# A change to a kernel

A Trainium2 kernel in raw Bass for eight cores. Each change is traced through the code before it is run; then its result is given, and at the end why.

## The inputs

From the reference program:

~~~python
kernel_name = 'mk_seq_postln_d1_jaxref_1024_321f17'
~~~

The reference program's inputs, by name, type and shape, before any split over the cores:

~~~text
L0_attn_hidden_states: float32 [8, 4096, 1024]
L0_attn_scaling: float32 [64]
L0_attn_qkv_w: float32 [1536, 1024]
L0_attn_qkv_b: float32 [1536]
L0_attn_o_w: float32 [1024, 1024]
L0_attn_o_b: float32 [1024]
L0_ffn_gate_w: float32 [1024, 8]
L0_ffn_gate_bias: float32 [8]
L0_ffn_w_gate: float32 [8, 1024, 512]
L0_ffn_w_up: float32 [8, 1024, 512]
L0_ffn_w_down: float32 [8, 512, 1024]
L0_ffn_sw_gate: float32 [1024, 1024]
L0_ffn_sw_up: float32 [1024, 1024]
L0_ffn_sw_down: float32 [1024, 1024]
~~~

## The kernel

This version passes the check below. Parts that the changes do not touch are left out, as marked.

~~~python
import math
import numpy as np
import concourse.bass as bass
import concourse.mybir as mybir
from concourse.bass_utils import run_bass_kernel_spmd
F32 = mybir.dt.float32
BF16 = mybir.dt.bfloat16
I32 = mybir.dt.int32
AF = mybir.ActivationFunctionType
ALU = mybir.AluOpType
AX = mybir.AxisListType
R_SOFTPLUS_0 = 1.442695041
NEG_C = -60.0
LN_EPS = 1e-5
ROUTED_SCALE = 2.5
RSQRT_SEED = 0x5F3759DF
S, D, H, KVH, DH = 4096, 1024, 16, 4, 64
E, I, SHI = 8, 512, 1024
QC = 512
NT = QC // 128
KT = S // 128
DI = D // 128
NQ = H // 2
N_QC = S // QC
NSUB = S // 128
IC = I // 128
SIC = SHI // 128
G = N_QC * NQ * KT
PER = NQ * KT
BT = 512
NBLK = 23
VW = KVH * 65
SIDE_FROM = 4
SIDE_RATE = 1.4
A_ORDER = [1, 2, 3, 4, 5, 6, 0, 7]
class Own:
    def __init__(self, nc, eng, name):
        self.eng = eng
        self.sem = nc.alloc_semaphore(name)
        self.n = 0
    def mark(self, instr):
        instr.then_inc(self.sem, 1)
        self.n += 1
        return self.n
    def settle(self):
        if self.n:
            self.eng.wait_ge(self.sem, self.n)
class Side:
    def __init__(self, post, query):
        self.post, self.query = post, query
        self.main = self.q = None
        self.within = False
        self.due = []
    def advance(self):
        if self.q is not None:
            if next(self.q):
                self.q = None
        elif self.due and not self.within:
            self.q = self.query(self.due.pop(0))
            next(self.q)
        elif self.main is not None:
            end = next(self.main, None)
            if end is None:
                self.main = None
            else:
                self.within = not end
    def group(self, n):
        rel = n % PER
        if n % KT == 8 and n // KT + 1 < G // KT:
            self.due.append(n // KT + 1)
        if rel == SIDE_FROM and n >= PER:
            assert self.main is None
            self.main = self.post(n // PER - 1)
        if rel >= SIDE_FROM:
            for _ in range(int((rel - SIDE_FROM + 1) * SIDE_RATE) - int((rel - SIDE_FROM) * SIDE_RATE)):
                self.advance()
    def last(self):
        assert self.main is None and not self.due
        self.main = self.post(N_QC - 1)
        while self.main is not None:
            self.advance()
class Tiles:
    def __init__(self):
        self.n = 0
    def next(self):
        self.n += 1
        return self.n - 1
def view(t, off, dims):
    a = t.ap()
    return bass.AP(a.tensor, off, [[a.ap[0][0], a.ap[0][1]]] + dims)
def build_program():
    nc = bass.Bass("TRN2", target_bir_lowering=False)
    sy, pe, vc, sc, gp = nc.sync, nc.tensor, nc.vector, nc.scalar, nc.gpsimd
    x_h = nc.dram_tensor("x", [S, D], F32, kind="ExternalInput").ap()
    wqkv_h = nc.dram_tensor("wqkv", [D, 1536], F32, kind="ExternalInput").ap()
    bqkv_h = nc.dram_tensor("bqkv", [1536], F32, kind="ExternalInput").ap()
    scal_h = nc.dram_tensor("scaling", [DH], F32, kind="ExternalInput").ap()
    wo_h = nc.dram_tensor("wo", [D, D], F32, kind="ExternalInput").ap()
    bo_h = nc.dram_tensor("bo", [D], F32, kind="ExternalInput").ap()
    wgate_h = nc.dram_tensor("wgate", [D, E], F32, kind="ExternalInput").ap()
    bgate_h = nc.dram_tensor("bgate", [E], F32, kind="ExternalInput").ap()
    wg_h = nc.dram_tensor("wg", [E, D, I], F32, kind="ExternalInput").ap()
    wu_h = nc.dram_tensor("wu", [E, D, I], F32, kind="ExternalInput").ap()
    wd_h = nc.dram_tensor("wd", [E, I, D], F32, kind="ExternalInput").ap()
    swg_h = nc.dram_tensor("swg", [D, SHI], F32, kind="ExternalInput").ap()
    swu_h = nc.dram_tensor("swu", [D, SHI], F32, kind="ExternalInput").ap()
    swd_h = nc.dram_tensor("swd", [SHI, D], F32, kind="ExternalInput").ap()
    out_h = nc.dram_tensor("out", [S, D], F32, kind="ExternalOutput").ap()
    xt_h = nc.dram_tensor("xt", [N_QC, 128, DI * QC], BF16, kind="Internal").ap()
    r_h = nc.dram_tensor("r2", [S, D], F32, kind="Internal").ap()
    xg_h = nc.dram_tensor("xg", [E * S, D], BF16, kind="Internal").ap()
    ewb_h = nc.dram_tensor("ewb", [E * 3 * 128, 4096], BF16, kind="Internal").ap()
    y_h = nc.dram_tensor("y", [NBLK * BT, D], F32, kind="Internal").ap()
    def sb(name, cols, dt):
        return nc.alloc_sbuf_tensor(name, [128, cols], dt)
    KTb = sb("KTb", 2 * S, BF16)
    V = sb("V", KT * VW, BF16)
    wq = sb("wq", DI * D, BF16)
    xq = sb("xq", DI * QC, BF16)
    QT = sb("QT", NQ * QC, BF16)
    P = sb("P", 4 * 2 * QC, BF16)
    attnT = sb("attnT", NT * D, BF16)
    aF = sb("aF", DI * QC, BF16)
    wo = sb("wo_b", DI * D, BF16)
    swg = sb("swg_b", DI * SHI, BF16)
    swu = sb("swu_b", DI * SHI, BF16)
    swd = sb("swd_b", SIC * D, BF16)
    r1 = sb("r1", NT * D, F32)
    x1b = sb("x1b", NT * D, BF16)
    hb = sb("hb", SIC * QC, BF16)
    th = sb("th", 2 * QC, F32)
    boB = sb("boB", D, F32)
    vbB = sb("vbB", KVH * DH, F32)
    wgb = sb("wgb", DI * E, BF16)
    identb = sb("identb", 128, BF16)
    trib = sb("trib", 128, BF16)
    onesb = sb("onesb", 128, BF16)
    zeros = sb("zeros", D, BF16)
    bgB = sb("bgB", E, F32)
    scal64 = nc.alloc_sbuf_tensor("scal64", [64, 4], F32)
    scale128 = sb("scale128", 1, F32)
    bq = sb("bq", 10, F32)
    beff = sb("beff", NQ, F32)
    low8 = sb("low8", 64, F32)
    inc8 = sb("inc8", 64, F32)
# ... lines 146 to 162 left out
    MK = sb("MK", NSUB * 16, F32)
    W = sb("W", NSUB * 2, F32)
    RW = sb("RW", NSUB * 2, F32)
    prod = sb("prod", 512, F32)
    den = sb("den", 4, F32)
    ridx = sb("ridx", NSUB * 2, I32)
    pidx = sb("pidx", NSUB * 2, I32)
    blk = sb("blk", 24 * 8, F32)
    blk2 = sb("blk2", 24 * 4, F32)
    bbx = sb("bbx", 16, F32)
    xidx = sb("xidx", 24, I32)
    widx = sb("widx", 72, I32)
    psS = nc.alloc_psum_tensor("psS", [128, 2048], F32)
    psO = nc.alloc_psum_tensor("psO", [128, 1024], F32)
    psX = nc.alloc_psum_tensor("psX", [128, 1024], F32)
    psXb = psX.bitcast(BF16)
    ewt = [[KTb[:, 0:4096], KTb[:, 4096:8192], V[:, 0:4096]], [wq[:, 0:4096], wq[:, 4096:8192], QT[:, 0:4096]]]
    xrow = [xq[:, 0:4096], V[:, 4096:8192]]
    xT = [P, aF]
    ystage = [swg.bitcast(F32), swu.bitcast(F32)]
    yrow = [swd.bitcast(F32), wo.bitcast(F32)]
    at32, xb32 = attnT.bitcast(F32), x1b.bitcast(F32)
    rrow = [r1[:, j * D:(j + 1) * D] for j in range(4)]
    rrow += [at32[:, 0:D], at32[:, D:2 * D], xb32[:, 0:D], xb32[:, D:2 * D]]
    NR = len(rrow)
    v_own = Own(nc, vc, "v_own")
    a_own = Own(nc, sc, "a_own")
    g_own = Own(nc, gp, "g_own")
    sem = nc.alloc_semaphore
    small_in = sem("small_in")
    masks = sem("masks_made")
    consts = sem("consts_made")
    sp_in, sp_out = sem("softplus_in"), sem("softplus_out")
    wkv_in, wq_in, wo_in, sw_in = sem("wkv_in"), sem("wq_in"), sem("wo_in"), sem("sw_in")
    xa_in = [sem(f"xa_in{s}") for s in range(4)]
    xa_cast = sem("xa_cast")
    x_done = sem("side_done")
    x_free = [sem(f"side_free{b}") for b in range(2)]
    kv_done = sem("kv_done")
    k_put, v_put = sem("k_put"), sem("v_put")
    xt_out = [sem(f"xt_out{i}") for i in range(2)]
    xq_in = sem("xq_in")
    scores, probs, pv, merged = sem("scores"), sem("probs"), sem("pv"), sem("merged")
    r1_in = [sem(f"r1_in{j}") for j in range(4)]
    r_out = [sem(f"r_out{j}") for j in range(4)]
    x1b_made = sem("x1b_made")
    th_made = sem("th_made")
    sel_made = sem("sel_made")
    rows_made = sem("rows_made")
    rows_out = sem("rows_out")
    blank = sem("rows_blank")
    ew_out = sem("ew_out")
    table = sem("table_made")
# ... lines 216 to 231 left out
    qtile = {}
    turned = {}
    downs = {}
    def bank(k):
        return psX[:, (k % 2) * 512:(k % 2 + 1) * 512]
    def bankb(k):
        return psXb[:, (k % 2) * 1024:(k % 2 + 1) * 1024]
    def seen(eng, k):
        eng.wait_ge(x_free[k % 2], k // 2 + 1)
    def tensor_program():
        tiles = Tiles()
        def take():
            k = tiles.next()
            if k >= 2:
                pe.wait_ge(x_free[k % 2], k // 2)
            return k
        pe.wait_ge(consts, 1)
        pe.wait_ge(wkv_in, 16)
        for i, c in enumerate(A_ORDER):
            buf = xq if i % 2 == 0 else aF
            for s in range(NT):
                k = take()
                pe.wait_ge(xa_cast, 4 * i + s + 1)
                for di in range(DI):
                    mm = pe.transpose(bankb(k)[:, di * 128:(di + 1) * 128],
                                      x1b[:, s * D + di * 128:s * D + (di + 1) * 128], identb[:])
                mm.then_inc(x_done, 1)
                turned["a", i, s] = k
            seen(pe, turned["a", i, 2])
            seen(pe, turned["a", i, 3])
            for kk in range(2):
                if i:
                    pe.wait_ge(k_put, 2 * (i - 1) + kk + 1)
                for di in range(DI):
                    mm = pe.matmul(psS[:, kk * 512:(kk + 1) * 512],
                                   hb[:, di * 512 + kk * 128:di * 512 + (kk + 1) * 128],
                                   buf[:, di * QC:(di + 1) * QC], start=(di == 0), stop=(di == DI - 1))
                mm.then_inc(kv_done, 1)
            for s in range(NT):
                if i and s % 2 == 0:
                    pe.wait_ge(v_put, 2 * (i - 1) + s // 2 + 1)
                for di in range(DI):
                    mm = pe.matmul(psS[:, 1024 + s * 256:1024 + (s + 1) * 256],
                                   buf[:, di * QC + s * 128:di * QC + (s + 1) * 128],
                                   hb[:, di * 512 + 256:(di + 1) * 512], start=(di == 0), stop=(di == DI - 1))
                if s % 2 == 1:
                    mm.then_inc(kv_done, 1)
        def pe_query(g):
            c, p = divmod(g, NQ)
            k = take()
            if p == 0 and c:
                pe.wait_ge(xq_in, 16 * c)
            for di in range(DI):
                mm = pe.matmul(bank(k), wq[:, di * D + p * 128:di * D + (p + 1) * 128],
                               xq[:, di * QC:(di + 1) * QC], start=(di == 0), stop=(di == DI - 1))
                if di < DI - 1:
                    yield False
# ... lines 289 to 291 left out
        def pe_post(c):
            pe.wait_ge(merged, NQ * (c + 1))
            tk = []
            for j in range(NT):
# ... lines 296 to 306 left out
            for j in range(NT):
                seen(pe, tk[j])
                for m in range(2):
                    k = take()
                    for di in range(DI):
                        mm = pe.matmul(bank(k), aF[:, di * QC + j * 128:di * QC + (j + 1) * 128],
                                       wo[:, di * D + m * 512:di * D + (m + 1) * 512],
                                       start=(di == 0), stop=(di == DI - 1))
# ... lines 315 to 335 left out
            for j in range(NT):
                seen(pe, tk[j])
                for di in range(DI):
                    mm = pe.matmul(bank(k)[:, j * E:(j + 1) * E], aF[:, di * QC + j * 128:di * QC + (j + 1) * 128],
                                   wgb[:, di * E:(di + 1) * E], start=(di == 0), stop=(di == DI - 1))
                if j < NT - 1:
# ... lines 342 to 345 left out
            for ic in range(SIC):
                for w in (swg, swu):
                    k = take()
                    for di in range(DI):
                        mm = pe.matmul(bank(k), w[:, di * SHI + ic * 128:di * SHI + (ic + 1) * 128],
                                       aF[:, di * QC:(di + 1) * QC], start=(di == 0), stop=(di == DI - 1))
                        if di < DI - 1:
                            yield False
# ... lines 354 to 370 left out
            for j in range(NT):
                for m in range(2):
                    k = take()
                    if j == 0 and m == 0:
                        seen(pe, hk[SIC - 2])
                    for ic in range(SIC):
# ... lines 377 to 385 left out
                    yield True
        pe.wait_ge(wq_in, 16)
        for _ in pe_query(0):
            pass
        pe.wait_ge(k_put, 2 * N_QC)
        pe.wait_ge(v_put, 2 * N_QC)
        side = Side(pe_post, pe_query)
        def pv_tile(m):
            g, kt = divmod(m, KT)
            slot = (m % 4) * 2 * QC
            for hd in range(2):
                gv = 2 * ((g % NQ) // 4) + hd
                for qt in range(NT):
                    mm = pe.matmul(psO[:, hd * 512 + qt * 65:hd * 512 + (qt + 1) * 65],
                                   P[:, slot + hd * QC + qt * 128:slot + hd * QC + (qt + 1) * 128],
                                   V[:, kt * VW + gv * 65:kt * VW + (gv + 1) * 65],
                                   start=(kt == 0 and qt == 0), stop=(kt == KT - 1), skip_group_check=True)
            return mm
        for n in range(G + 2):
            if n < G:
                g, kt = divmod(n, KT)
                p = g % NQ
                so = (n % 2) * 1024
                kc = (p // 4) * S + kt * 128
                if kt == 0:
                    seen(pe, qtile[g])
                if n >= 2:
                    pe.wait_ge(probs, n - 1)
                pe.matmul(psS[:, so:so + QC], KTb[0:64, kc:kc + 128], QT[0:64, p * QC:(p + 1) * QC],
                          start=True, stop=True, tile_position=(0, 0))
                pe.matmul(psS[:, so + QC:so + 2 * QC], KTb[64:128, kc:kc + 128], QT[64:128, p * QC:(p + 1) * QC],
                          start=True, stop=True, tile_position=(64, 0)).then_inc(scores, 1)
                side.group(n)
            else:
                pe.wait_ge(probs, n - 1)
            m = n - 2
            if m >= 0 and m % KT:
                if m % KT == 1:
                    if m // KT:
                        pe.wait_ge(merged, m // KT)
                    pv_tile(m - 1)
                mm = pv_tile(m)
                if m % KT == KT - 1:
                    mm.then_inc(pv, 1)
        side.last()
        def turn(b):
            pe.wait_ge(xr_in[b % 2], 16 * (b // 2 + 1))
            for j in range(NT):
                t = NT * b + j
                if t >= 2:
                    pe.wait_ge(xt_put[t % 2], t // 2)
                else:
                    seen(pe, tiles.n - 2 + (tiles.n + t) % 2)
                for di in range(DI):
                    mm = pe.transpose(bankb(t)[:, di * 128:(di + 1) * 128],
                                      xrow[b % 2][:, j * D + di * 128:j * D + (di + 1) * 128], identb[:])
                mm.then_inc(t_done, 1)
        turn(0)
        for b in range(NBLK):
# ... lines 445 to 447 left out
            for ic in range(IC):
                n = IC * b + ic
                for w, put, done in ((0, sg_made, g_done), (1, h_made, u_done)):
                    if n >= 2:
                        pe.wait_ge(put, n - 1)
                    for di in range(DI):
                        mm = pe.matmul(psS[:, (n % 2) * 1024 + w * 512:(n % 2) * 1024 + (w + 1) * 512],
                                       ewt[b % 2][w][:, di * I + ic * 128:di * I + (ic + 1) * 128],
                                       xT[b % 2][:, di * BT:(di + 1) * BT], start=(di == 0), stop=(di == DI - 1))
# ... lines 457 to 467 left out
                        h0 = (b % 2) * 2048 + ic * BT + j * 128
                        mm = pe.matmul(psO[:, m * 512:(m + 1) * 512], hb[:, h0:h0 + 128],
                                       ewt[b % 2][2][:, ic * D + m * 512:ic * D + (m + 1) * 512],
                                       start=(ic == 0), stop=(ic == IC - 1))
                    mm.then_inc(y_done, 1)
    def scalar_program():
        tiles = Tiles()
        sc.wait_ge(sp_in, 1)
        a_own.mark(sc.activation(scal64[:, 1:2], scal64[:, 1:2], AF.Exp, scale=-1.0))
        a_own.settle()
        sc.activation(scal64[:, 1:2], scal64[:, 1:2], AF.Ln, bias=1.0).then_inc(sp_out, 1)
        def keys(i, kk):
            c = A_ORDER[i]
            sc.wait_ge(kv_done, 4 * i + kk + 1)
            sc.activation(KTb[:, kk * S + c * QC:kk * S + (c + 1) * QC], psS[:, kk * 512:(kk + 1) * 512],
                          AF.Identity, bias=bq[:, NQ + kk:NQ + kk + 1]).then_inc(k_put, 1)
        for i in range(N_QC):
            buf = xq if i % 2 == 0 else aF
            if i >= 2:
                sc.wait_ge(kv_done, 4 * (i - 1))
                if A_ORDER[i - 2]:
                    sc.wait_ge(xt_out[i % 2], 16 * (i // 2))
            for s in range(NT):
                k = tiles.next()
                sc.wait_ge(x_done, k + 1)
                sc.copy(view(buf, s * 128, [[QC, DI], [1, 128]]),
                        view(psXb, (k % 2) * 1024, [[128, DI], [1, 128]])).then_inc(x_free[k % 2], 1)
                if i and s in (1, 3):
                    keys(i - 1, s // 2)
        keys(N_QC - 1, 0)
        keys(N_QC - 1, 1)
        def act_query(g):
            tiles.next()
            for _ in range(DI - 1):
                yield False
            yield True
        def act_post(c):
            for j in range(NT):
# ... lines 506 to 520 left out
            for _ in range(NT - 1):
                yield False
            sc.wait_ge(x_done, k + 1)
            sc.activation(st[:, 0:32], bank(k)[:, 0:32], AF.Tanh, scale=0.5).then_inc(x_free[k % 2], 1)
            yield True
            for ic in range(SIC):
                k = tiles.next()
                for _ in range(DI - 1):
                    yield False
                sc.wait_ge(x_done, k + 1)
                sc.activation(th[:, (ic % 2) * QC:(ic % 2 + 1) * QC], bank(k), AF.Tanh, scale=0.5).then_inc(th_made, 1)
                yield True
                tiles.next()
# ... lines 534 to 544 left out
        for _ in act_query(0):
            pass
        side = Side(act_post, act_query)
        for n in range(G):
            sc.wait_ge(scores, n + 1)
            sc.activation(P[:, (n % 4) * 2 * QC:(n % 4 + 1) * 2 * QC], psS[:, (n % 2) * 1024:(n % 2 + 1) * 1024],
                          AF.Exp, bias=NEG_C).then_inc(probs, 1)
            if n:
# ... lines 553 to 555 left out
        def turn_out(b):
            for j in (0, 2):
                t = NT * b + j
                sc.wait_ge(t_done, t + 1)
                sc.copy(view(xT[b % 2], j * 128, [[BT, DI], [1, 128]]),
                        view(psXb, 0, [[128, DI], [1, 128]])).then_inc(xt_put[0], 1)
        turn_out(0)
        for b in range(NBLK):
            for ic in range(IC):
                n = IC * b + ic
                sc.wait_ge(g_done, n + 1)
                if n >= 2:
                    sc.wait_ge(h_made, n - 1)
                sc.activation(th[:, (n % 2) * BT:(n % 2 + 1) * BT], psS[:, (n % 2) * 1024:(n % 2) * 1024 + 512],
                              AF.Silu).then_inc(sg_made, 1)
            if b + 1 < NBLK:
                turn_out(b + 1)
            for j in range(NT):
                n = 8 * b + 2 * j
                sc.wait_ge(y_done, n + 1)
                if b >= 2 and j == 0:
                    sc.wait_ge(y_out[b % 2], 64 * (b // 2))
                sc.copy(ystage[b % 2][:, j * D:j * D + 512], psO[:, 0:512]).then_inc(y_put[0], 1)
        for t in range(NSUB):
            if t % 4 == 0:
                sc.wait_ge(ln_made, t // 4 + 1)
            o = 60 + (t // 4 % 2) * 16
            sc.activation(rrow[t % NR], rrow[t % NR], AF.Identity, scale=lnt[:, o + t % 4:o + t % 4 + 1],
                          bias=lnt[:, o + 4 + t % 4:o + 5 + t % 4]).then_inc(o_made, 1)
    def vector_program():
        tiles = Tiles()
        def free(k, instr):
            instr.then_inc(x_free[k % 2], 1)
# ... lines 589 to 592 left out
        vc.memset(onesb[:], 1.0)
        vc.memset(zeros[:], 0.0)
        vc.memset(cnt[:], 0.0)
        vc.memset(view(V, 64, [[VW, KT], [65, KVH]]), 1.0).then_inc(masks, 1)
        vc.wait_ge(consts, 1)
        vc.wait_ge(small_in, 16 * 14)
        v_own.mark(vc.tensor_scalar_add(bgB[:], bgB[:], 0.5))
        v_own.mark(vc.tensor_scalar_mul(scal64[:, 1:2], scal64[:, 0:1], -1.0))
        v_own.settle()
        v_own.mark(vc.tensor_max(scal64[:, 1:2], scal64[:, 0:1], scal64[:, 1:2]))
        v_own.settle()
        vc.tensor_single_scalar(scal64[:, 2:3], scal64[:, 0:1], 0.0, ALU.max).then_inc(sp_in, 1)
        vc.wait_ge(sp_in, 1)
        def cast(i, s):
            vc.wait_ge(xa_in[s], 16 * (i + 1))
            if i:
                vc.wait_ge(x_done, 4 * (i - 1) + s + 1)
            vc.tensor_copy(x1b[:, s * D:(s + 1) * D], r1[:, s * D:(s + 1) * D]).then_inc(xa_cast, 1)
        def values(i, h):
            c = A_ORDER[i]
            vc.wait_ge(kv_done, 4 * i + 2 + h + 1)
            for s in (2 * h, 2 * h + 1):
                ins = vc.tensor_tensor(view(V, (4 * c + s) * VW, [[65, KVH], [1, DH]]),
                                       view(psS, 1024 + s * 256, [[DH, KVH], [1, DH]]),
                                       view(vbB, 0, [[DH, KVH], [1, DH]]), ALU.add)
            ins.then_inc(v_put, 1)
        for s in range(NT):
            cast(0, s)
        vc.wait_ge(sp_out, 1)
        v_own.mark(vc.tensor_add(scal64[:, 3:4], scal64[:, 2:3], scal64[:, 1:2]))
        v_own.settle()
        v_own.mark(vc.tensor_scalar_mul(scal64[:, 3:4], scal64[:, 3:4], R_SOFTPLUS_0 / math.sqrt(DH)))
        v_own.settle()
        v_own.mark(vc.tensor_copy(scale128[0:64, 0:1], scal64[:, 3:4]))
        v_own.mark(vc.tensor_copy(scale128[64:128, 0:1], scal64[:, 3:4]))
        v_own.settle()
        v_own.mark(vc.tensor_tensor(beff[:, 0:NQ], bq[:, 0:NQ], view(scale128, 0, [[0, NQ]]), ALU.mult))
        for i in range(1, N_QC):
            for s in range(NT):
                cast(i, s)
                if s in (1, 3):
                    values(i - 1, s // 2)
        values(N_QC - 1, 0)
        values(N_QC - 1, 1)
        for i in range(N_QC * NT):
            tiles.next()
        def dve_query(g):
            p = g % NQ
            k = tiles.next()
            for _ in range(DI - 1):
                yield False
            vc.wait_ge(x_done, k + 1)
            free(k, vc.tensor_scalar(QT[:, p * QC:(p + 1) * QC], bank(k), scale128[:, 0:1], beff[:, p:p + 1],
                                     ALU.mult, ALU.add))
            yield True
        def turn_out(k, j):
            vc.wait_ge(x_done, k + 1)
            free(k, vc.tensor_copy(view(aF, j * 128, [[QC, DI], [1, 128]]),
                                   view(psXb, (k % 2) * 1024, [[128, DI], [1, 128]])))
        MV, VA, RS, NM, TT = 48, 56, 60, 64, 68
# ... lines 653 to 669 left out
        def dve_post(c):
# ... lines 671 to 679 left out
            for j in range(NT):
                for m in range(2):
# ... lines 682 to 686 left out
                    free(k, vc.tensor_tensor(half, bank(k), half, ALU.add))
                    seen(vc, k)
                    v_own.mark(vc.bn_stats(lnt[:, 12 * j + 6 * m:12 * j + 6 * m + 6], half))
                    yield True
# ... lines 691 to 697 left out
            if c:
                vc.wait_ge(rows_out, 128 * c)
            for i in range(7):
                if i in (0, 2, 4, 6):
# ... lines 702 to 822 left out
        def dve_place(c, k):
# ... lines 824 to 839 left out
            vc.tensor_copy(ridx[:, 8 * c:8 * c + 8], RW[:, 8 * c:8 * c + 8]).then_inc(rows_made, 1)
            seen(vc, k)
            yield
            if c == N_QC - 1:
                gt = view(blk, 0, [[8, 8], [1, 8]])
                v_own.mark(vc.tensor_tensor(gt, view(cnt, 0, [[1, 8], [0, 8]]), view(half8, 0, [[0, 8], [1, 8]]),
# ... lines 846 to 864 left out
                yield
                v_own.mark(vc.tensor_single_scalar(eb, eb, float(E - 1), ALU.min))
                v_own.settle()
                v_own.mark(vc.tensor_tensor(ob, view(blk2, 0, [[1, 24], [0, 8]]), view(iota8, 0, [[0, 24], [1, 8]]),
# ... lines 869 to 880 left out
                v_own.settle()
                v_own.mark(vc.tensor_single_scalar(xi, xi, float(E * S // 4 - 1), ALU.min))
                v_own.mark(vc.tensor_scalar(eb, eb, 384.0, iotap[:, 0:1], ALU.mult, ALU.add))
                v_own.settle()
# ... lines 885 to 901 left out
        for _ in dve_query(0):
            pass
        side = Side(dve_post, dve_query)
        def merge(g):
            p = g % NQ
            vc.wait_ge(pv, g + 1)
            v_own.mark(vc.reciprocal(view(mrgR, 0, [[4, 2], [1, 4]]), view(psO, 64, [[512, 2], [65, 4]])))
            v_own.settle()
            vc.tensor_tensor(view(attnT, p * 128, [[64, 2], [D, 4], [1, 64]]),
                             view(psO, 0, [[512, 2], [65, 4], [1, 64]]),
                             view(mrgR, 0, [[4, 2], [1, 4], [0, 64]]), ALU.mult).then_inc(merged, 1)
            vc.wait_ge(merged, g + 1)
        vc.wait_ge(xt_out[1], 16 * 4)
        for n in range(G):
            if n % KT == 2 and n > 2:
                merge(n // KT - 1)
            side.group(n)
        merge(G // KT - 1)
        side.last()
        def turn_out2(b):
            for j in (1, 3):
                t = NT * b + j
                vc.wait_ge(t_done, t + 1)
                vc.tensor_copy(view(xT[b % 2], j * 128, [[BT, DI], [1, 128]]),
                               view(psXb, 1024, [[128, DI], [1, 128]])).then_inc(xt_put[1], 1)
        turn_out2(0)
        for b in range(NBLK):
            for ic in range(IC):
# ... lines 930 to 932 left out
                vc.tensor_tensor(hb[:, (b % 2) * 2048 + ic * BT:(b % 2) * 2048 + (ic + 1) * BT],
                                 th[:, (n % 2) * BT:(n % 2 + 1) * BT],
                                 psS[:, (n % 2) * 1024 + 512:(n % 2) * 1024 + 1024], ALU.mult).then_inc(h_made, 1)
            if b + 1 < NBLK:
                turn_out2(b + 1)
            for j in range(NT):
                n = 8 * b + 2 * j + 1
                vc.wait_ge(y_done, n + 1)
                if b >= 2 and j == 0:
                    vc.wait_ge(y_out[b % 2], 64 * (b // 2))
                vc.tensor_copy(ystage[b % 2][:, j * D + 512:(j + 1) * D], psO[:, 512:1024]).then_inc(y_put[1], 1)
# ... lines 944 to 967 left out
    def gpsimd_program():
        def rounded(dst, src, cols):
            return gp.dma_start(dst.ap().rearrange("p (c i) -> p c i", i=cols),
                                src.rearrange("(c p) i -> p c i", p=128))
# ... lines 972 to 977 left out
        gp.iota(iotap[:], pattern=[[0, 1]], base=0, channel_multiplier=1, allow_small_or_imprecise_dtypes=True)
        gp.wait_ge(masks, 1)
        gp.affine_select(out=trib[:], in_=trib[:], compare_op=ALU.is_gt, fill=0.0, base=0,
                         pattern=[[1, 128]], channel_multiplier=-1)
        gp.affine_select(out=low8[:], in_=low8[:], compare_op=ALU.is_gt, fill=0.0, base=0,
                         pattern=[[1, 8], [-1, 8]], channel_multiplier=0)
        gp.affine_select(out=inc8[:], in_=inc8[:], compare_op=ALU.is_ge, fill=0.0, base=0,
                         pattern=[[1, 8], [-1, 8]], channel_multiplier=0)
        gp.affine_select(out=low4[:], in_=low4[:], compare_op=ALU.is_gt, fill=0.0, base=0,
                         pattern=[[1, 4], [-1, 4]], channel_multiplier=0)
        g_own.mark(gp.memset(identb[:], 0.0))
        g_own.settle()
        gp.affine_select(out=identb[:], in_=identb[:], compare_op=ALU.not_equal, fill=1.0, base=0,
                         pattern=[[-1, 128]], channel_multiplier=1).then_inc(consts, 1)
        rounded(wq, wqkv_h[:, 0:1024], D).then_inc(wq_in, 16)
        gp.wait_ge(wq_in, 16)
        rounded(wo, wo_h, D).then_inc(wo_in, 16)
        rounded(wgb, wgate_h, E).then_inc(sw_in, 16)
        rounded(swg, swg_h, SHI).then_inc(sw_in, 16)
        rounded(swu, swu_h, SHI).then_inc(sw_in, 16)
        rounded(swd, swd_h, D).then_inc(sw_in, 16)
        def expert_rounded(e, m):
            src = (wg_h[e], wu_h[e], wd_h[e])[m]
            cols = I if m < 2 else D
            r = (e * 3 + m) * 128
            gp.dma_start(ewb_h[r:r + 128, :].rearrange("p (c i) -> p c i", i=cols),
                         src.rearrange("(c p) i -> p c i", p=128)).then_inc(ew_out, 16)
        for c in range(N_QC):
            if c < N_QC - 1:
                gp.wait_ge(merged, NQ * c + 4)
                for i in range(4 * c, min(4 * c + 4, 24)):
                    expert_rounded(i // 3, i % 3)
            gp.wait_ge(rows_made, c + 1)
            gp.wait_ge(blank, 16 * E * (c + 1))
            for j in range(NT):
                for k in range(2):
                    i = (NT * c + j) * 2 + k
                    gp.indirect_dma_start(xg_h[:, :], bass.IndirectOffsetOnAxis(ap=ridx[:, i:i + 1], axis=0),
                                          x1b[:, j * D:(j + 1) * D], None).then_inc(rows_out, 16)
        xg4 = xg_h.rearrange("(r a) d -> r (a d)", a=4)
        gp.wait_ge(table, 1)
        gp.wait_ge(ew_out, 16 * 24)
        def rows(b):
            if b == 0:
                gp.wait_ge(rows_out, 128 * N_QC)
            if b >= 2:
                gp.wait_ge(t_done, NT * (b - 1))
            gp.indirect_dma_start(xrow[b % 2], None, xg4,
                                  bass.IndirectOffsetOnAxis(ap=xidx[:, b:b + 1], axis=0)).then_inc(xr_in[b % 2], 16)
        def weights(b, m, s):
            gp.indirect_dma_start(ewt[b % 2][m], None, ewb_h[:, :],
                                  bass.IndirectOffsetOnAxis(ap=widx[:, 3 * b + m:3 * b + m + 1], axis=0)).then_inc(s, 16)
        for b in range(NBLK):
            if b < 2:
# ... lines 1032 to 1034 left out
                rows(b)
            else:
                rows(b)
                gp.wait_ge(u_done, IC * (b - 1))
# ... lines 1039 to 1047 left out
                gp.wait_ge(s_made, t - 3)
            for k in range(2):
                gp.indirect_dma_start(yrow[k][:, (t % 4) * D:(t % 4 + 1) * D], None, y_h[:, :],
                                      bass.IndirectOffsetOnAxis(ap=pidx[:, 2 * t + k:2 * t + k + 1], axis=0),
                                      ).then_inc(yr_in[t % 4], 16)
    def sync_program():
        sy.dma_start(scal64[:, 0:1], scal_h.rearrange("(d a) -> d a", a=1)).then_inc(small_in, 16)
        for c in range(10):
            sy.dma_start(bq[:, c:c + 1], bqkv_h[c * 128:(c + 1) * 128].rearrange("(p a) -> p a", a=1),
                         allow_slow_non_contiguous=True).then_inc(small_in, 16)
        for dst, src, n in ((boB, bo_h, D), (vbB, bqkv_h[1280:1536], KVH * DH), (bgB, bgate_h, E)):
            sy.dma_start(dst[:, 0:n], bass.AP(src.tensor, src.offset, [[0, 128], [1, n]])).then_inc(small_in, 16)
        def turned_out(i):
            c = A_ORDER[i]
            if c:
                seen(sy, turned["a", i, 2])
                seen(sy, turned["a", i, 3])
                buf = xq if i % 2 == 0 else aF
                sy.dma_start(xt_h[c], buf[:, :]).then_inc(xt_out[i % 2], 16)
        for i, c in enumerate(A_ORDER):
            for s in range(NT):
                if i:
                    sy.wait_ge(xa_cast, 4 * (i - 1) + s + 1)
                row = c * QC + s * 128
                sy.dma_start(r1[:, s * D:(s + 1) * D], x_h[row:row + 128, :]).then_inc(xa_in[s], 16)
            if i >= 1:
                turned_out(i - 1)
        turned_out(N_QC - 1)
        def residual(c):
            for j in range(NT):
                if c:
                    sy.wait_ge(r_out[j], 16 * c)
                else:
                    sy.wait_ge(xa_cast, 4 * N_QC)
                row = c * QC + j * 128
                sy.dma_start(r1[:, j * D:(j + 1) * D], x_h[row:row + 128, :]).then_inc(r1_in[j], 16)
        def result(c):
            for j in range(NT):
                seen(sy, downs[c, j, 0])
                seen(sy, downs[c, j, 1])
                row = c * QC + j * 128
                sy.dma_start(r_h[row:row + 128, :], r1[:, j * D:(j + 1) * D]).then_inc(r_out[j], 16)
        def blank_rows(c):
            if c:
                sy.wait_ge(rows_out, 128 * c)
            else:
                sy.wait_ge(masks, 1)
            for e in range(E):
                row = e * S + c * QC
                sy.dma_start(xg_h[row:row + QC, :].rearrange("(p a) d -> p a d", a=4),
                             view(zeros, 0, [[0, 4], [1, D]])).then_inc(blank, 16)
        residual(0)
        blank_rows(0)
        for c in range(N_QC):
            if c + 1 < N_QC:
                sy.wait_ge(x_done, qtile[NQ * c + NQ - 1] + 1)
                if c == 0:
                    sy.wait_ge(xt_out[0], 16 * 3)
                    sy.wait_ge(xt_out[1], 16 * 4)
                sy.dma_start(xq[:, :], xt_h[c + 1]).then_inc(xq_in, 16)
            if c:
                result(c - 1)
                residual(c)
                blank_rows(c)
        result(N_QC - 1)
        def rload(t):
            if t < NR:
                for j in range(4):
                    sy.wait_ge(r_out[j], 16 * N_QC)
                if t >= 6:
                    sy.wait_ge(rows_out, 128 * N_QC)
            else:
                sy.wait_ge(o_out[t % NR], 16 * (t // NR))
            sy.dma_start(rrow[t % NR], r_h[t * 128:(t + 1) * 128, :]).then_inc(rr_in[t % NR], 16)
        for t in range(NR):
            rload(t)
# ... lines 1124 to 1129 left out
        for t in range(NSUB):
            sy.wait_ge(o_made, t + 1)
            sy.dma_start(out_h[t * 128:(t + 1) * 128, :], rrow[t % NR]).then_inc(o_out[t % NR], 16)
            if t >= 2 and t - 2 + NR < NSUB:
                rload(t - 2 + NR)
        for i in range(NR):
# ... lines 1136 to 1143 left out
def _head_perm():
    rep = H // KVH
    qperm = []
    for p in range(H // 2):
        e = 2 * (p // rep) * rep + p % rep
        qperm += [e, e + rep]
    rows = []
    for h in qperm:
        rows += list(range(DH * h, DH * h + DH))
    return np.array(rows)
def make_inputs(kw, b):
# ... lines 1155 to 1167 left out
    d["wd"] = np.ascontiguousarray(kw["L0_ffn_w_down"])
    d["swg"] = np.ascontiguousarray(kw["L0_ffn_sw_gate"])
    d["swu"] = np.ascontiguousarray(kw["L0_ffn_sw_up"])
    d["swd"] = np.ascontiguousarray(kw["L0_ffn_sw_down"])
    return {k: np.ascontiguousarray(v).astype(np.float32) for k, v in d.items()}
def kernel(**inputs):
    nc = build_program()
    in_maps = [make_inputs(inputs, i) for i in range(8)]
    res = run_bass_kernel_spmd(nc, in_maps, core_ids=list(range(8)))
    out = np.stack([res.results[i]["out"] for i in range(8)], axis=0)
    return out.astype(np.float32)
~~~

## The check

Each version is built for the chip and then run in the instruction-level simulator with its race detector on. The run must end, and the outputs must be finite and agree with the reference within bounds. A version can fail by a data race, a semaphore race, a deadlock, NaN or inf, wrong values, a read of memory that it has not written, or a refusal by the build. The simulator fills memory that was never written with NaN and refuses most reads of bytes that still belong to an earlier tile. The race detector takes semaphore waits and drains, with what follows from them, as order. Queue order serves between TensorE's matmuls and transposes, except in the row-tile case below; on another engine it does not order a compute instruction's write after an earlier compute instruction's read, whatever the distance. It also counts as data races, when nothing orders them, two engines on one PSUM bank and 32-partition quadrant, reads included; two matmuls from different row tiles of one tiling mode into one bank and quadrant; and two Pool instructions in which different Q7 cores both read or both write the same 16 partitions, the cores being counted from each operand's start partition. A wait on an engine's compute instruction covers its earlier compute instructions. Most reads of SBUF or PSUM bytes last written under another tensor's name are refused, padding included.

## Change 1, to the kernel above

~~~diff
--- before.py
+++ after.py
@@ -32,7 +32,6 @@
 VW = KVH * 65
 SIDE_FROM = 4
 SIDE_RATE = 1.4
-A_ORDER = [1, 2, 3, 4, 5, 6, 0, 7]
 class Own:
     def __init__(self, nc, eng, name):
         self.eng = eng
@@ -176,6 +175,8 @@
     psO = nc.alloc_psum_tensor("psO", [128, 1024], F32)
     psX = nc.alloc_psum_tensor("psX", [128, 1024], F32)
     psXb = psX.bitcast(BF16)
+    xhome = [xq] + [w for w in (swg, swu, swd) for _ in range(2)] + [aF]
+    xhome = [(t, DI * QC * (1 - c % 2) if 0 < c < N_QC - 1 else 0) for c, t in enumerate(xhome)]
     ewt = [[KTb[:, 0:4096], KTb[:, 4096:8192], V[:, 0:4096]], [wq[:, 0:4096], wq[:, 4096:8192], QT[:, 0:4096]]]
     xrow = [xq[:, 0:4096], V[:, 4096:8192]]
     xT = [P, aF]
@@ -200,7 +201,7 @@
     x_free = [sem(f"side_free{b}") for b in range(2)]
     kv_done = sem("kv_done")
     k_put, v_put = sem("k_put"), sem("v_put")
-    xt_out = [sem(f"xt_out{i}") for i in range(2)]
+    xt_out = sem("xt_out")
     xq_in = sem("xq_in")
     scores, probs, pv, merged = sem("scores"), sem("probs"), sem("pv"), sem("merged")
     r1_in = [sem(f"r1_in{j}") for j in range(4)]
@@ -247,8 +248,8 @@
             return k
         pe.wait_ge(consts, 1)
         pe.wait_ge(wkv_in, 16)
-        for i, c in enumerate(A_ORDER):
-            buf = xq if i % 2 == 0 else aF
+        for i in range(N_QC):
+            buf, b0 = xhome[i]
             for s in range(NT):
                 k = take()
                 pe.wait_ge(xa_cast, 4 * i + s + 1)
@@ -265,14 +266,14 @@
                 for di in range(DI):
                     mm = pe.matmul(psS[:, kk * 512:(kk + 1) * 512],
                                    hb[:, di * 512 + kk * 128:di * 512 + (kk + 1) * 128],
-                                   buf[:, di * QC:(di + 1) * QC], start=(di == 0), stop=(di == DI - 1))
+                                   buf[:, b0 + di * QC:b0 + (di + 1) * QC], start=(di == 0), stop=(di == DI - 1))
                 mm.then_inc(kv_done, 1)
             for s in range(NT):
                 if i and s % 2 == 0:
                     pe.wait_ge(v_put, 2 * (i - 1) + s // 2 + 1)
                 for di in range(DI):
                     mm = pe.matmul(psS[:, 1024 + s * 256:1024 + (s + 1) * 256],
-                                   buf[:, di * QC + s * 128:di * QC + (s + 1) * 128],
+                                   buf[:, b0 + di * QC + s * 128:b0 + di * QC + (s + 1) * 128],
                                    hb[:, di * 512 + 256:(di + 1) * 512], start=(di == 0), stop=(di == DI - 1))
                 if s % 2 == 1:
                     mm.then_inc(kv_done, 1)
@@ -477,20 +478,15 @@
         a_own.settle()
         sc.activation(scal64[:, 1:2], scal64[:, 1:2], AF.Ln, bias=1.0).then_inc(sp_out, 1)
         def keys(i, kk):
-            c = A_ORDER[i]
             sc.wait_ge(kv_done, 4 * i + kk + 1)
-            sc.activation(KTb[:, kk * S + c * QC:kk * S + (c + 1) * QC], psS[:, kk * 512:(kk + 1) * 512],
+            sc.activation(KTb[:, kk * S + i * QC:kk * S + (i + 1) * QC], psS[:, kk * 512:(kk + 1) * 512],
                           AF.Identity, bias=bq[:, NQ + kk:NQ + kk + 1]).then_inc(k_put, 1)
         for i in range(N_QC):
-            buf = xq if i % 2 == 0 else aF
-            if i >= 2:
-                sc.wait_ge(kv_done, 4 * (i - 1))
-                if A_ORDER[i - 2]:
-                    sc.wait_ge(xt_out[i % 2], 16 * (i // 2))
+            buf, b0 = xhome[i]
             for s in range(NT):
                 k = tiles.next()
                 sc.wait_ge(x_done, k + 1)
-                sc.copy(view(buf, s * 128, [[QC, DI], [1, 128]]),
+                sc.copy(view(buf, b0 + s * 128, [[QC, DI], [1, 128]]),
                         view(psXb, (k % 2) * 1024, [[128, DI], [1, 128]])).then_inc(x_free[k % 2], 1)
                 if i and s in (1, 3):
                     keys(i - 1, s // 2)
@@ -609,10 +605,9 @@
                 vc.wait_ge(x_done, 4 * (i - 1) + s + 1)
             vc.tensor_copy(x1b[:, s * D:(s + 1) * D], r1[:, s * D:(s + 1) * D]).then_inc(xa_cast, 1)
         def values(i, h):
-            c = A_ORDER[i]
             vc.wait_ge(kv_done, 4 * i + 2 + h + 1)
             for s in (2 * h, 2 * h + 1):
-                ins = vc.tensor_tensor(view(V, (4 * c + s) * VW, [[65, KVH], [1, DH]]),
+                ins = vc.tensor_tensor(view(V, (4 * i + s) * VW, [[65, KVH], [1, DH]]),
                                        view(psS, 1024 + s * 256, [[DH, KVH], [1, DH]]),
                                        view(vbB, 0, [[DH, KVH], [1, DH]]), ALU.add)
             ins.then_inc(v_put, 1)
@@ -911,7 +906,7 @@
                              view(psO, 0, [[512, 2], [65, 4], [1, 64]]),
                              view(mrgR, 0, [[4, 2], [1, 4], [0, 64]]), ALU.mult).then_inc(merged, 1)
             vc.wait_ge(merged, g + 1)
-        vc.wait_ge(xt_out[1], 16 * 4)
+        vc.wait_ge(xt_out, 16 * (N_QC - 1))
         for n in range(G):
             if n % KT == 2 and n > 2:
                 merge(n // KT - 1)
@@ -989,9 +984,12 @@
         g_own.settle()
         gp.affine_select(out=identb[:], in_=identb[:], compare_op=ALU.not_equal, fill=1.0, base=0,
                          pattern=[[-1, 128]], channel_multiplier=1).then_inc(consts, 1)
+        gp.wait_ge(xa_cast, 12)
         rounded(wq, wqkv_h[:, 0:1024], D).then_inc(wq_in, 16)
-        gp.wait_ge(wq_in, 16)
+        gp.wait_ge(xa_cast, 4 * N_QC)
         rounded(wo, wo_h, D).then_inc(wo_in, 16)
+        gp.wait_ge(xt_out, 16 * (N_QC - 1))
+        gp.wait_ge(v_put, 2 * N_QC)
         rounded(wgb, wgate_h, E).then_inc(sw_in, 16)
         rounded(swg, swg_h, SHI).then_inc(sw_in, 16)
         rounded(swu, swu_h, SHI).then_inc(sw_in, 16)
@@ -1002,10 +1000,18 @@
             r = (e * 3 + m) * 128
             gp.dma_start(ewb_h[r:r + 128, :].rearrange("p (c i) -> p c i", i=cols),
                          src.rearrange("(c p) i -> p c i", p=128)).then_inc(ew_out, 16)
+        def blank_rows(c, e):
+            row = e * S + c * QC
+            gp.dma_start(xg_h[row:row + QC, :].rearrange("(p a) d -> p a d", a=4),
+                         view(zeros, 0, [[0, 4], [1, D]])).then_inc(blank, 16)
         for c in range(N_QC):
-            if c < N_QC - 1:
-                gp.wait_ge(merged, NQ * c + 4)
-                for i in range(4 * c, min(4 * c + 4, 24)):
+            if c:
+                gp.wait_ge(rows_out, 128 * c)
+            for e in range(E):
+                gp.wait_ge(merged, min(NQ * c + 4 + 6 * e // 7, G // KT) if c else e + 1)
+                blank_rows(c, e)
+                if 1 <= c <= 6 and e % 2 == 1:
+                    i = 4 * (c - 1) + e // 2
                     expert_rounded(i // 3, i % 3)
             gp.wait_ge(rows_made, c + 1)
             gp.wait_ge(blank, 16 * E * (c + 1))
@@ -1057,28 +1063,22 @@
                          allow_slow_non_contiguous=True).then_inc(small_in, 16)
         for dst, src, n in ((boB, bo_h, D), (vbB, bqkv_h[1280:1536], KVH * DH), (bgB, bgate_h, E)):
             sy.dma_start(dst[:, 0:n], bass.AP(src.tensor, src.offset, [[0, 128], [1, n]])).then_inc(small_in, 16)
-        def turned_out(i):
-            c = A_ORDER[i]
-            if c:
-                seen(sy, turned["a", i, 2])
-                seen(sy, turned["a", i, 3])
-                buf = xq if i % 2 == 0 else aF
-                sy.dma_start(xt_h[c], buf[:, :]).then_inc(xt_out[i % 2], 16)
-        for i, c in enumerate(A_ORDER):
+        for c in range(N_QC):
             for s in range(NT):
-                if i:
-                    sy.wait_ge(xa_cast, 4 * (i - 1) + s + 1)
+                if c:
+                    sy.wait_ge(xa_cast, 4 * (c - 1) + s + 1)
                 row = c * QC + s * 128
                 sy.dma_start(r1[:, s * D:(s + 1) * D], x_h[row:row + 128, :]).then_inc(xa_in[s], 16)
-            if i >= 1:
-                turned_out(i - 1)
-        turned_out(N_QC - 1)
+        sy.wait_ge(xa_cast, 4 * N_QC)
+        for c in range(1, N_QC):
+            seen(sy, turned["a", c, 2])
+            seen(sy, turned["a", c, 3])
+            buf, b0 = xhome[c]
+            sy.dma_start(xt_h[c], buf[:, b0:b0 + DI * QC]).then_inc(xt_out, 16)
         def residual(c):
             for j in range(NT):
                 if c:
                     sy.wait_ge(r_out[j], 16 * c)
-                else:
-                    sy.wait_ge(xa_cast, 4 * N_QC)
                 row = c * QC + j * 128
                 sy.dma_start(r1[:, j * D:(j + 1) * D], x_h[row:row + 128, :]).then_inc(r1_in[j], 16)
         def result(c):
@@ -1087,28 +1087,16 @@
                 seen(sy, downs[c, j, 1])
                 row = c * QC + j * 128
                 sy.dma_start(r_h[row:row + 128, :], r1[:, j * D:(j + 1) * D]).then_inc(r_out[j], 16)
-        def blank_rows(c):
-            if c:
-                sy.wait_ge(rows_out, 128 * c)
-            else:
-                sy.wait_ge(masks, 1)
-            for e in range(E):
-                row = e * S + c * QC
-                sy.dma_start(xg_h[row:row + QC, :].rearrange("(p a) d -> p a d", a=4),
-                             view(zeros, 0, [[0, 4], [1, D]])).then_inc(blank, 16)
         residual(0)
-        blank_rows(0)
         for c in range(N_QC):
             if c + 1 < N_QC:
                 sy.wait_ge(x_done, qtile[NQ * c + NQ - 1] + 1)
                 if c == 0:
-                    sy.wait_ge(xt_out[0], 16 * 3)
-                    sy.wait_ge(xt_out[1], 16 * 4)
+                    sy.wait_ge(xt_out, 16 * (N_QC - 1))
                 sy.dma_start(xq[:, :], xt_h[c + 1]).then_inc(xq_in, 16)
             if c:
                 result(c - 1)
                 residual(c)
-                blank_rows(c)
         result(N_QC - 1)
         def rload(t):
             if t < NR:
~~~

### Trace

1. The hunks, in the diff's order.
- `A_ORDER` is removed, so phase A runs chunks 0..7 in order.
- `xhome` is added: a buffer and column offset for each chunk, in xq, swg, swu, swd and aF.
- `xt_out` becomes one semaphore instead of two.
- The tensor program takes `buf, b0 = xhome[i]` for the K and V matmul operands.
- The scalar program uses `xhome` for its copies out of psX. The waits on `kv_done` and `xt_out` before buffer reuse go, and `keys` indexes by `i`.
- `values` indexes V by `i`.
- Vector's wait before the main loop becomes `xt_out` at 112.
- GpSimd's weight loads get waits on `xa_cast`, `xt_out` and `v_put`; the wait on `wq_in` goes.
- `blank_rows` moves from sync to GpSimd, paced by `merged`; the expert casts move one chunk later.
- Sync issues all x loads first, then the xt stores; `residual(0)` loses its own wait.

2. `xhome` by hand. The list is xq, swg, swg, swu, swu, swd, swd, aF, which is 8 entries. The offset for 0 < c < 7 is `4096 * (1 - c % 2)`: c=1 gives 0, c=2 gives 4096, c=6 gives 4096; c=0 and c=7 give 0. swg and swu have DI*SHI = 8192 columns and swd has SIC*D = 8192. The highest column written is 4096 + 384 + 7*512 + 127 = 8191, in bounds. `view` takes the partition stride from the tensor itself, so the 8192 row is right. No allocation grows.

3. Phase A on ScalarE. Two waits that guarded buffer reuse are gone. Is any buffer still reused? Eight chunks have eight disjoint regions, so there is no earlier reader. The copy still has `sc.wait_ge(x_done, k + 1)`, and `keys(i - 1, ...)` has its own `kv_done` wait, 4*(i-1)+kk+1. PE writes psS banks 0 and 1 again only after `k_put`, and banks 2 and 3 after `v_put`. The psX banks are handed over through `x_free`. None of these leaned on the removed waits.

4. Phase A on TensorE. At i=0 the tiles are 0..3, and `seen` on tiles 2 and 3 waits for x_free[0] and x_free[1] at 2. At i=3 they are 12..15, waiting for 7 and 8 // with tile 14 the value is 14//2+1 = 8, and tile 15 gives 15//2+1 = 8. Correction: both values are 8, not 7 and 8. At i=7, tiles 30 and 31 give 16. A wait on ScalarE's copy of s=3 covers its earlier ones, so all four strips of `buf` are written before the matmuls read them.

5. Does chunk 0 survive in xq for `pe_query(0..7)`? It used to be loaded seventh; now it is first. The only other writer of xq is `sy.dma_start(xq[:, :], xt_h[c + 1])`, which waits for `x_done` of `qtile[7]`, that is, the last query of chunk 0. ScalarE's chunks 1..7 go elsewhere. xq keeps chunk 0, and PE has already seen its copies.

6. K and V placement. `keys` writes columns kk*S + i*QC and `values` writes (4*i+s)*VW. x rows are loaded at `c * QC + s * 128` in the same plain order, so the index and data agree. The ones columns come from the memset that raises `masks`. PE waits for k_put 16 and v_put 16 before scores.

7. The x loads and xt stores on sync. For c=1, s=0 the r1 load waits for xa_cast 1; for c=7, s=3 it waits for 28. Each waits for the cast that read the same r1 slot. Then `sy.wait_ge(xa_cast, 4 * N_QC)` stands before the stores and also before `residual(0)`, so the wait removed from `residual` is covered. Stores c=1..7 wait for both parities of x_free. Could Vector's later increments meet these waits early? Tile 32 reaches Vector only after PE's `take` waits for x_free[0] at 16, so the first 16 on each side are ScalarE's. Closed.

8. `xt_out` shared by seven DMAs. The Trainium skill's DMA page warns that with DMAs in flight on one semaphore an intermediate count does not tell which has landed. The three waits shown (Vector, GpSimd, sync) all ask for 16*7 = 112, the full total, and nothing else raises it. `xt_h[0]` is never written, but reads are of `xt_h[c + 1]`, 1..7, after that wait.

9. Overwriting staged x with weights. The swg, swu and swd loads follow `xt_out` at 112 and `v_put` at 16. The first covers the store reads. The second is Vector's `values(7, 1)`, which waited for kv_done 32, PE's last phase A matmul; that covers all PE reads, and behind them ScalarE's writes. The reads of weights come later in pe_post; its `sw_in` wait is among the left-out lines. The bytes stay under the tensors' own names.

10. aF holds chunk 7. Its next writer shown is Vector's `turn_out` in dve_post, after Vector waits for xt_out 112 and, through `values`, kv_done 32. Store and PE reads are both ordered before it.

11. Start-up deadlock? GpSimd waits for xa_cast 12 after raising `consts`. cast(2, 3) needs x_done 8 and the values of chunk 0, hence PE on wkv only; the wkv load is in left-out lines. PE needs `wq_in` only after phase A. Waiting for xa_cast 32 and xt_out 112 needs sync, whose loads and stores need casts and copies, not wq or sw. No cycle. Dropping the `wq_in` wait exposes nothing: wo is a different tensor and PE waits for wq_in itself.

12. `blank_rows` on GpSimd. zeros is memset before the instruction that raises `masks`, and GpSimd waited for masks. Source and destination are both BF16, so a plain copy is legal on this queue; the repeated rows are in the source. For each c, eight DMAs add 128, and `gp.wait_ge(blank, 16 * E * (c + 1))` asks for the whole total before the scatters. Blanks for chunk c follow rows_out 128*c, so every scatter of chunk c-1 has landed. The same order held by semaphores, not queue order.

13. Can the `merged` pacing hang? c=0 asks for 1..8. c=1 asks for 12 + 6*e//7: 12, 12, 13, 14, 15, 16, 17, 18. c=7 asks for 60, 60, 61, 62, 63, 64, 64, 64 after the min; 64 merges exist. The reverse edge shown is `vc.wait_ge(rows_out, 128 * c)` in dve_post(c). dve_post(2) starts at n=516+256=772, after merge(23) at n=770 gives merged 24; it needs chunk 1's scatter, which needs at most merged 18 and rows_made 2. dve_post(7) starts at n=1796, when merged is 56, but chunk 6 asks for up to 48+4+6 = 58. Is this a cycle?

14. Following step 13 properly: by the same form chunk 1 asks for 18 while dve_post(2) starts at 24, so chunk 6 (max 58) should be compared with dve_post(7), starting at n = 7*256+256+4? `rel == SIDE_FROM and n >= PER` starts `post(n // PER - 1)`, so post(7) would be n=2052, beyond G=2048, and comes from `side.last()`, after merge(63). Post(2) is at n=772, consistent. Post(6) is at n=1796 with merged 56 and needs chunk 5, max 40+4+6 = 50. post(7) runs at merged 64 and needs 58. Chunk 7's 64 is reached by `merge(G // KT - 1)` before `side.last()`. No cycle; step 13's last start was mislabelled.

15. Expert casts. c=1..6 with e=1,3,5,7 gives i = 4(c-1)+0..3: 0..3 first, 20..23 last, 24 in all. `ew_out` at 16*24 is reachable and is the full total.

16. Sync's removed waits. It no longer waits for rows_out in chunks; `rload` asks for r_out and, for t >= 6 (the x1b rows), rows_out 1024 on its own. The r1 and attnT rows are covered by r_out behind `downs`.

17. Forecast. No step leaves a fault. The riskiest new access is the weight DMA into swg, swu and swd over staged x; `gp.wait_ge(xt_out, 16 * (N_QC - 1))` with `gp.wait_ge(v_put, 2 * N_QC)` closes it. The pacing by `merged` also closes, by the counts in step 14. The left-out lines keep some doubt. The version is expected to pass.

Verdict before the run: it passes the check (chance of passing: 88 in 100).

### Result

The version passed the check. It also gave the right result on a Trainium2 chip.

## Why change 1 passed

A near version deadlocked:

~~~text
DeadlockException: Deadlock detected!
simulate(): machine quiescent with 5 timeline(s) still parked — deadlock:
  Core 0: PL is stuck at I-39676 (EventSemaphore, just before kernel.py:1005): merged (Sem128) is 64 and must be >= 65. Everything found on this core that adds to it has run; DVE I-38015 (TensorTensor, kernel.py:905) is the last in program order.
  Core 0: ACT is stuck at I-35302 (EventSemaphore, just before kernel.py:556): turn_done (Sem152) is 0 and must be >= 1. PE I-27435 (Matmult, kernel.py:441) would add 1, but comes 9 instructions after I-27426, where PE is stuck; 91 more instructions would add to it.
[cut]
~~~

From that version to this one:

~~~diff
--- before.py
+++ after.py
@@ -1009,5 +1009,5 @@
                 gp.wait_ge(rows_out, 128 * c)
             for e in range(E):
-                gp.wait_ge(merged, NQ * c + 4 + 6 * e // 7 if c else e + 1)
+                gp.wait_ge(merged, min(NQ * c + 4 + 6 * e // 7, G // KT) if c else e + 1)
                 blank_rows(c, e)
                 if 1 <= c <= 6 and e % 2 == 1:
~~~

The riskiest place is the pacing of GpSimd by `merged` in the moved `blank_rows` loop. `merged` rises by one per `merge(g)`, and `G // KT` = 2048 // 32 = 64 merges exist.

For c = 7 the uncapped expression `NQ * c + 4 + 6 * e // 7` gives 60, 60, 61, 62, 63, 64, 65, 66 for e = 0..7. The last two can never be met. `min(..., G // KT)` holds them at 64. For c = 6 the highest value is 58, so the cap acts only on the last chunk.

The near version's message shows this: the Pool engine is stuck where `merged` "is 64 and must be >= 65", the e = 6 wait, and everything that adds to it has run. Chunk 7's scatters are issued later in GpSimd's program, then the expert-row gathers. So PE's stall in front of the matmult that would raise `turn_done`, and ACT's behind it, likely follow from the missing gathers.

The rule comes from code and message: a wait above the total of all increments never ends.

The capped waits also close no cycle: `dve_post(6)` starts with `merged` at 56 and needs chunk 5's scatters, which ask for at most 50. Chunk 7 needs 64, which `merge(G // KT - 1)` supplies before `side.last()`.

The trace in hindsight. Step 13 decided it: it recounted the capped values for c = 7 and matched them to 64 merges; step 14 excluded the cycle.

False steps:
- Step 4, "waiting for 7 and 8": both are 8, as the step itself corrects.
- Step 5, "The only other writer of xq": `rows(b)` also gathers into `xrow[0]`, which is xq, for even b; at b = 0 it first waits for `rows_out` 1024, so chunk 0 is unharmed.
- Step 13, "dve_post(7) starts at n=1796": that is `dve_post(6)`; post 7 comes from `side.last()`, as step 14 corrects.

- Step 11, "cast(2, 3) needs x_done 8 and the values of chunk 0", is incomplete: on Vector `values(1, 0)` comes before it and waits for `kv_done` 7. PE reaches that count on wkv alone, so the conclusion stands.

Steps 9 and 11 left the `sw_in` wait and the wkv load to left-out lines; the pass settles both in the simulator.

To carry over. When work is moved behind waits paced by a formula on another engine's counter, evaluate the formula at the last chunk's last trips and compare it with the total of increments that the program makes; then check the reverse waits for a cycle.
